# Rescheduling of Vector engine work in the attention phase: key reordering and inversion of the softmax sums

A Trainium2 kernel in raw Bass, reviewed for correctness before it was run.

## The reference

~~~python
import numpy as np
import jax
import jax.numpy as jnp
def _softmax(x, axis=-1):
    return jax.nn.softmax(x, axis=axis)
def _gelu(x):
    return jax.nn.gelu(x, approximate=True)
def _silu(x):
    return jax.nn.silu(x)
def _sigmoid(x):
    return jax.nn.sigmoid(x)
def _layernorm(x, axis=-1, eps=1e-05):
    m = jnp.mean(x, axis=axis, keepdims=True)
    v = jnp.var(x, axis=axis, keepdims=True)
    return (x - m) / jnp.sqrt(v + eps)
def _scatter_add(tgt, idx, src, axis=0):
    return tgt.at[idx].add(src)
def _segment_sum(src, seg, n):
    return jax.ops.segment_sum(src, seg, n)
kernel_name = 'mk_prb_d1_jaxref_r8_ec6bf3'
def setup_inputs(seed: int=0):
    np.random.seed(seed)
    _w = jnp.asarray
    def _L0_attn_setup():
        import jax, jax.numpy as jnp
        import numpy as np
        import math
        EMB = 128
        HEADS = 16
        B, S = (2, 256)
        key = jax.random.key(seed)
        k_x, k_wq, k_bq, k_wu, k_bu = jax.random.split(key, 5)
        lim = 1.0 / math.sqrt(EMB)
        x = jax.random.normal(k_x, (B, S, EMB), dtype=jnp.float32)
        wq = jax.random.uniform(k_wq, (EMB, EMB), jnp.float32, -lim, lim)
        bq = jax.random.uniform(k_bq, (EMB,), jnp.float32, -lim, lim)
        wu = jax.random.uniform(k_wu, (EMB, EMB), jnp.float32, -lim, lim)
        bu = jax.random.uniform(k_bu, (EMB,), jnp.float32, -lim, lim)
        return {'x': x, 'wq': wq, 'bq': bq, 'wu': wu, 'bu': bu}
    _L0_attn_in = _L0_attn_setup()
    def _L0_ffn_setup():
        import jax, jax.numpy as jnp
        import numpy as np
        D_IN, D_HID = (128, 512)
        def _ternary(key, shape):
            return jax.random.randint(key, shape, -1, 2).astype(jnp.float32)
        def _tlin(x, w, s):
            return jnp.einsum('bsi,oi->bso', x, w) * s
        key = jax.random.key(seed)
        ks = jax.random.split(key, 12)
        inv = lambda fan: 1.0 / np.sqrt(fan).astype(np.float32)
        return {'x': jax.random.normal(ks[0], (4, 256, D_IN), dtype=jnp.float32), 'w1_w': _ternary(ks[1], (D_HID, D_IN)), 'w1_s': jax.random.uniform(ks[2], (D_HID,), dtype=jnp.float32) * inv(D_IN), 'w2_w': _ternary(ks[3], (D_HID, D_IN)), 'w2_s': jax.random.uniform(ks[4], (D_HID,), dtype=jnp.float32) * inv(D_IN), 'h1_w': _ternary(ks[5], (D_HID, D_HID)), 'h1_s': jax.random.uniform(ks[6], (D_HID,), dtype=jnp.float32) * inv(D_HID), 'h2_w': _ternary(ks[7], (D_HID, D_HID)), 'h2_s': jax.random.uniform(ks[8], (D_HID,), dtype=jnp.float32) * inv(D_HID), 'w3_w': _ternary(ks[9], (D_IN, D_HID)), 'w3_s': jax.random.uniform(ks[10], (D_IN,), dtype=jnp.float32) * inv(D_HID)}
    _L0_ffn_in = _L0_ffn_setup()
    _d = {'L0_attn_x': _L0_attn_in['x'], 'L0_attn_wq': _L0_attn_in['wq'], 'L0_attn_bq': _L0_attn_in['bq'], 'L0_attn_wu': _L0_attn_in['wu'], 'L0_attn_bu': _L0_attn_in['bu'], 'L0_ffn_w1_w': _L0_ffn_in['w1_w'], 'L0_ffn_w1_s': _L0_ffn_in['w1_s'], 'L0_ffn_w2_w': _L0_ffn_in['w2_w'], 'L0_ffn_w2_s': _L0_ffn_in['w2_s'], 'L0_ffn_h1_w': _L0_ffn_in['h1_w'], 'L0_ffn_h1_s': _L0_ffn_in['h1_s'], 'L0_ffn_h2_w': _L0_ffn_in['h2_w'], 'L0_ffn_h2_s': _L0_ffn_in['h2_s'], 'L0_ffn_w3_w': _L0_ffn_in['w3_w'], 'L0_ffn_w3_s': _L0_ffn_in['w3_s']}
    _x0 = _d['L0_attn_x']
    _d['L0_attn_x'] = jax.random.normal(jax.random.fold_in(jax.random.key(seed), 1), (32, 256, 128), dtype=_x0.dtype)
    del _x0
    return _d
def reference(L0_attn_x, L0_attn_wq, L0_attn_bq, L0_attn_wu, L0_attn_bu, L0_ffn_w1_w, L0_ffn_w1_s, L0_ffn_w2_w, L0_ffn_w2_s, L0_ffn_h1_w, L0_ffn_h1_s, L0_ffn_h2_w, L0_ffn_h2_s, L0_ffn_w3_w, L0_ffn_w3_s):
    def _L0_attn_ref(x, wq, bq, wu, bu):
        import jax, jax.numpy as jnp
        import numpy as np
        import math
        EMB = 128
        HEADS = 16
        B, S = (2, 256)
        b, s, emb = x.shape
        hd = emb // HEADS
        q = jnp.einsum('bse,oe->bso', x, wq) + bq
        qh = q.reshape(HEADS, b, s, hd)
        kh = qh
        vh = qh
        scale = 1.0 / math.sqrt(emb)
        scores = jnp.einsum('hbqd,hbkd->hbqk', qh, kh) * scale
        attn = jax.nn.softmax(scores, axis=-1)
        out = jnp.einsum('hbqk,hbkd->hbqd', attn, vh)
        out = out.reshape(b, s, emb)
        return jnp.einsum('bse,oe->bso', out, wu) + bu
    def _L0_ffn_ref(x, w1_w, w1_s, w2_w, w2_s, h1_w, h1_s, h2_w, h2_s, w3_w, w3_s):
        import jax, jax.numpy as jnp
        import numpy as np
        D_IN, D_HID = (128, 512)
        def _ternary(key, shape):
            return jax.random.randint(key, shape, -1, 2).astype(jnp.float32)
        def _tlin(x, w, s):
            return jnp.einsum('bsi,oi->bso', x, w) * s
        h = jax.nn.silu(_tlin(x, w1_w, w1_s)) * _tlin(x, w2_w, w2_s)
        h = jax.nn.gelu(_tlin(h, h1_w, h1_s), approximate=False)
        h = jax.nn.gelu(_tlin(h, h2_w, h2_s), approximate=False)
        return _tlin(h, w3_w, w3_s)
    x = L0_attn_x
    xn = _layernorm(x, axis=-1)
    x = x + _L0_attn_ref(xn, L0_attn_wq, L0_attn_bq, L0_attn_wu, L0_attn_bu) + _L0_ffn_ref(xn, L0_ffn_w1_w, L0_ffn_w1_s, L0_ffn_w2_w, L0_ffn_w2_s, L0_ffn_h1_w, L0_ffn_h1_s, L0_ffn_h2_w, L0_ffn_h2_s, L0_ffn_w3_w, L0_ffn_w3_s)
    return x
_drawn_inputs = setup_inputs
def setup_inputs(seed=0):
    import zlib
    import numpy as np
    out = dict(_drawn_inputs(seed))
    spreads = {}
    factors = {}
    for name, (base, spread) in spreads.items():
        noise = np.random.default_rng([zlib.crc32(name.encode()), seed]).standard_normal(out[name].shape)
        drawn = base * np.exp(spread * noise) if base else spread * noise
        out[name] = jnp.asarray(drawn.astype(out[name].dtype))
    for name, factor in factors.items():
        out[name] = (out[name] * factor).astype(out[name].dtype)
    return out
~~~

## The kernel before

This version passed the check below.

Parts that the change does not touch are left out, as marked.

~~~python
from contextlib import ExitStack
import numpy as np
import concourse.bass as bass
from concourse import mybir
from concourse.alu_op_type import AluOpType as ALU
F32 = mybir.dt.float32
F32R = mybir.dt.float32r
BF16 = mybir.dt.bfloat16
I32 = mybir.dt.int32
ACT = mybir.ActivationFunctionType
AX = mybir.AxisListType
BATCH, SEQ, EMB, HID = 32, 256, 128, 512
TOKENS = BATCH * SEQ
P = 128
HEADS = 16
HD = EMB // HEADS
NJ = EMB // HD
HEAD_TOK = SEQ // NJ
POS = SEQ
EPS = 1e-5
SCORE_SCALE = 1.0 / float(np.sqrt(EMB))
TT = 512
SUB = TT // P
KB = HID // P
PAIRS = TOKENS // (2 * TT)
HF_RING = 4
LAG = 3
OPS = 3 * 2 * KB
FF_SLOTS = 3
# ... lines 30 to 32 left out
WCOLS = W3 + KB * P
SECTIONS = (WQ, H1), (H1, H2), (H2, WCOLS)
SCALES, BIAS_Q, BIAS_U, IDENT, WU = 0, 4 * KB + 1, 4 * KB + 2, 4 * KB + 3, 4 * KB + 3 + P
SMALL = WU + P
AT = 256
NB = AT // HEAD_TOK
A_TILES = TOKENS // AT
COLG = 4
GROUPS = NB // COLG
KEY_PARTS, DVE_PARTS = 4, 3
NBUF = 4
CHUNKS = POS // P
PARTS_OF_KEYS, PARTS_OF_QUERIES = (0, 1, 2, 0, 1, 2, 0, 1), (0, 1, 0, 1, 2, 1, 2, 0)
ROWS = len(PARTS_OF_KEYS) * HD
SHIFT_AT = 96
SHIFT_PARTS = 2
PV_ROWS = 32
def runs(parts):
    found = []
    for place, part in enumerate(parts):
        if found and part == found[-1][1] + found[-1][2]:
            found[-1][2] += 1
        else:
            found.append([place, part, 1])
    return found
KEY_LOADS, QUERY_LOADS = runs(PARTS_OF_KEYS), runs(PARTS_OF_QUERIES)
KEYS_LOADED, QUERIES_LOADED = 16 * len(KEY_LOADS), 16 * len(QUERY_LOADS)
# ... lines 60 to 64 left out
class Tile:
# ... lines 66 to 71 left out
    def laps(self, ring):
        return self.lap * (NBUF // ring) + self.at // ring
    def exists(self):
        return not isinstance(self.lap, int) or 0 <= self.number() < A_TILES
    def past(self, n):
# ... lines 77 to 80 left out
def feed_forward(nc, io, mem, sem):
# ... lines 82 to 88 left out
    FREE = 2
# ... lines 90 to 97 left out
    def by_pool(k):
        return k < 2 * KB and k % 2 == 1
    def low_made(wait, p, k):
        pool_made = sum(by_pool(i) for i in range(k))
# ... lines 102 to 107 left out
    with nc.Block() as block:
# ... lines 109 to 178 left out
        def _(dve):
# ... lines 180 to 225 left out
            def pair_of_tiles(p, more):
                for u in range(2):
                    for b in range(KB):
# ... lines 229 to 232 left out
                        nc.vector.scalar_tensor_tensor(out=hf[:, k % HF_RING], in0=ps_ff[:, slot, 1], scalar=scales[:, KB + b:KB + b + 1],
                                                       in1=silu_out[:, k % 2], op0=ALU.mult, op1=ALU.mult).then_inc(sem["gated"], 1)
                        if k >= LAG and not by_pool(k - LAG):
                            lo_part(p, k - LAG, 0, (k - LAG) // KB, (k - LAG) % KB)
                for k in range(2 * KB - LAG, 2 * KB):
# ... lines 238 to 279 left out
        def _(act):
# ... lines 281 to 316 left out
            def pair_of_tiles(p, more):
# ... lines 318 to 327 left out
                for u in range(2):
                    for b in range(KB):
                        gelu(p, 2, u, b)
                    if more and u == 0:
                        q_out(p + 1)
            high_weights(0)
# ... lines 334 to 366 left out
                        terms = [(w, a) for w in parts for a in (xn_hi, xn_lo)]
                        for n, (w, a) in enumerate(terms):
                            last = nc.tensor.matmul(ps_ff[:, j % FF_SLOTS, half], w[:, at + b * P:at + (b + 1) * P], a[:, u],
                                                    start=(n == 0), stop=(n == len(terms) - 1))
                    last.then_inc(sem["up_done"], 1)
            def hidden(p, layer, u, parts):
                at = (None, H1, H2)[layer]
                h_ready(pe, p, 8 * (layer - 1) + KB * (u + 1))
                for b in range(KB):
                    j = 8 + 4 * (layer - 1) + 2 * u + b // 2
                    if b % 2 == 0:
                        slot_is_free(pe, p, j)
                    terms = [(w, h, i) for i in range(KB) for w in parts for h in (h_hi, h_lo)]
                    for n, (w, h, i) in enumerate(terms):
                        c = at + i * HID + b * P
                        last = nc.tensor.matmul(ps_ff[:, j % FF_SLOTS, b % 2], w[:, c:c + P], h[:, (layer - 1) % 2, u, i],
                                                start=(n == 0), stop=(n == len(terms) - 1))
                    last.then_inc(sem["hidden_done"], 1)
            def down(p, u, parts):
                j = 16 + u
                slot_is_free(pe, p, j)
                h_ready(pe, p, 16 + KB * (u + 1))
                terms = [(w, h, i) for i in range(KB) for w in parts for h in (h_hi, h_lo)]
                for n, (w, h, i) in enumerate(terms):
                    c = W3 + i * P
                    last = nc.tensor.matmul(ps_ff[:, j % FF_SLOTS, 0], w[:, c:c + P], h[:, 0, u, i],
                                            start=(n == 0), stop=(n == len(terms) - 1))
                last.then_inc(sem["down_done"], 1)
            def pair_of_tiles(p, more, parts):
                up(p, 0, parts)
                up(p, 1, parts)
                hidden(p, 1, 0, parts)
                hidden(p, 1, 1, parts)
                if more:
                    transposes(p + 1, False)
                hidden(p, 2, 0, parts)
                if more:
                    q_product(p + 1)
                hidden(p, 2, 1, parts)
                down(p, 0, parts)
                down(p, 1, parts)
            def all_pairs(parts):
                with pe.Fori(0, PAIRS - 1) as p:
                    pair_of_tiles(p, True, parts)
                pair_of_tiles(PAIRS - 1, False, parts)
            transposes(0, True)
            pe.wait_ge(sem["w_hi_done"], 1)
            pe.wait_ge(sem["w_split"], 1)
            q_product(0)
            pe.wait_ge(sem["lo_max_ready"], len(SECTIONS))
            pe.wait_ge(sem["ones_ready"], 1)
            nc.tensor.matmul(ps_ff[0:1, 0, 0, 0:len(SECTIONS)], mem["ones"][:], mem["lo_max"][:], start=True, stop=True).then_inc(sem["lo_sum_ready"], 1)
            pe.wait_ge(sem["w_split"], 2)
            pe.wait_ge(sem["w_split_pool"], 1)
            pe.wait_ge(sem["flag_ready"], 2)
            general = pe.value_load(mem["flag"][0:1, 0:1])
            with pe.If(general != 0):
                all_pairs((w_hi, w_lo))
            with pe.Else():
                all_pairs((w_hi,))
FF_SEMS = ("sp_passed pool_passed dve_passed w_loaded0 w_loaded1 w_loaded2 w_hi_done w_split w_split_pool lo_max_ready lo_sum_ready flag_ready const_set ones_ready small_loaded "
           "xT_loaded x_loaded0 x_loaded1 stats_done moments_done var_ready rstd_ready sub_normed transposed "
           "xn_hi_done xn_lo_done q_product q_first q_rest_ready q_second q_third q_stored0 q_stored1 up_done silu_done "
           "gated hidden_done gelu_full h_hi_done h_lo_done h_lo_pool down_done ff_added").split()
ONES_BY_DVE = 2
POOL_FILLS = (1, 2, 4, 6)
MAX_FREE = 4
EXP_FREE = PV_FREE = PROJ_FREE = Y_FREE = 2
SHIFT_DMAS = 16 * SHIFT_PARTS * CHUNKS
def steps(engine, step):
    loops = (A_TILES - 5) // NBUF
    for t in range(-2, 2):
        step(Tile(0, t))
    with engine.Fori(0, loops) as lap:
        for at in range(2, 2 + NBUF):
            step(Tile(lap, at))
    for t in range(2 + NBUF * loops, A_TILES + 2):
        step(Tile(0, t))
def max_bank(k):
    return k % 3 if k < NB - 1 else 1
def max_bank_before(k):
    return max(i for i in range(-NB, k) if max_bank(i % NB) == max_bank(k))
def back(t, group):
    return (t, group) if group >= 0 else (t + -1, group + GROUPS)
def attention(nc, io, mem, sem):
    qk, qq, v_aug, probs = mem["qk"], mem["qq"], mem["v_aug"], mem["probs"]
    ps_max, ps_exp, ps_pv, ps_misc = mem["ps_max"], mem["ps_exp"], mem["ps_pv"], mem["ps_misc"]
    row_max, neg_max, shift_part = mem["row_max"], mem["neg_max"], mem["shift_part"]
    o_stage, o_feat, y_sum = mem["o_stage"], mem["o_feat"], mem["y_sum"]
    JC = NJ // CHUNKS
    with nc.Block() as block:
        @block.sync
        def _(sp):
            def load_keys(n):
                if n.past(2):
                    wait_alone(sp, sem["keys_by_dve"], DVE_PARTS * (n.number() - 1), sem["sp_passed"])
                    wait_alone(sp, sem["keys_by_act"], (KEY_PARTS - DVE_PARTS) * (n.number() - 1), sem["sp_passed"])
                for row, part, many in KEY_LOADS:
                    sp.dma_start(mem["k_raw"][row * HD:(row + many) * HD, n.at % 2], q_rows(io, n, part, many)).then_inc(sem[f"k_loaded{n.at % 2}"], 16)
            def load_queries(n):
                if n.past(NBUF):
                    wait_alone(sp, sem["exp_mm"], NB * (n.number() - NBUF + 1), sem["sp_passed"])
                for row, part, many in QUERY_LOADS:
                    sp.dma_start(qq[row * HD:(row + many) * HD, n.at % NBUF], q_rows(io, n, part, many)).then_inc(sem[f"q_loaded{n.at % NBUF}"], 16)
            def store_shift(n):
                cols = bass.ds(n.number() * AT, AT)
                wait_alone(sp, sem["shift_ready"], n.number() + 1, sem["sp_passed"])
                for c in range(CHUNKS):
                    for part in range(SHIFT_PARTS):
                        to = io["shift_rows"][part, c * JC:(c + 1) * JC, cols].rearrange("j (b t) -> b j t", t=HEAD_TOK)
                        sp.dma_start(to, shift_part[c * NB:(c + 1) * NB, n.at % 2, part].rearrange("b (j t) -> b j t", t=HEAD_TOK)
                                     ).then_inc(sem["shift_stored"], 16)
            def load_shift(n):
                cols = bass.ds(n.number() * AT, AT)
                wait_alone(sp, sem["shift_stored"], SHIFT_DMAS * (n.number() + 1), sem["sp_passed"])
                sp.dma_start(qq[SHIFT_AT:SHIFT_AT + SHIFT_PARTS, n.at % NBUF], io["shift_rows"][:, :, cols]).then_inc(sem[f"shift_set{n.at % 2}"], 16)
            def read_features(n):
                b, groups = n.at % 2, io["o_rows"][bass.ds(n.number() * COLG, COLG)]
                wait_alone(sp, sem[f"o_written{b}"], 16 * (n.laps(2) + 1), sem["sp_passed"])
                wait_alone(sp, sem["projected"], PROJ_FREE + n.number() - 1, sem["sp_passed"])
                for w in range(2):
                    rows = groups[:, w * HD:(w + 1) * HD].rearrange("g d (j c) -> (d j) g c", j=NJ)
                    sp.dma_start(o_feat[:, b, w].rearrange("p (g c) -> p g c", g=COLG), rows).then_inc(sem[f"o_read{b}"], 16)
            def step(t):
                if (t + 3).exists() and (t + 3).past(2):
                    load_keys(t + 3)
                if (t + 1).exists():
                    store_shift(t + 1)
                if (t + 3).exists():
                    load_queries(t + 3)
                if (t + 1).exists():
                    load_shift(t + 1)
                if (t + -1).exists():
                    read_features(t + -1)
                n = t + -2
                if n.exists():
                    wait_alone(sp, sem["y_done"], Y_FREE + n.number() + 1, sem["sp_passed"])
                    cols = bass.ds(n.number() * AT, AT)
                    sp.dma_start(io["out"][:, cols], y_sum[:, cols]).then_inc(sem["y_stored"], 16)
            load_queries(Tile(0, 0))
            steps(sp, step)
            wait_alone(sp, sem["y_stored"], 16 * A_TILES, sem["sp_passed"])
        @block.gpsimd
        def _(pool):
            for n in range(ONES_BY_DVE):
                pool.memset(qq[ROWS:P, n].rearrange("p j t -> p (j t)"), 0.0).then_inc(sem["rows_set"], 1)
                wait_alone(pool, sem["rows_set"], n + 1, sem["pool_passed"])
            pool.memset(v_aug[:].rearrange("p n c v -> p (n c v)"), 0.0).then_inc(sem["v_set"], 1)
            wait_alone(pool, sem["v_set"], 1, sem["pool_passed"])
            pool.memset(v_aug[:, :, :, HD:2 * HD], 1.0).then_inc(sem["v_set"], 1)
            wait_alone(pool, sem["v_set"], 2, sem["pool_passed"])
            for n in range(ONES_BY_DVE, NBUF):
                pool.memset(qk[ROWS:P, n].rearrange("p b c -> p (b c)"), 1.0).then_inc(sem["rows_set"], 1)
                wait_alone(pool, sem["rows_set"], POOL_FILLS[n] - 1, sem["pool_passed"])
                pool.memset(qq[ROWS:P, n].rearrange("p j t -> p (j t)"), 0.0).then_inc(sem["rows_set"], 1)
                wait_alone(pool, sem["rows_set"], POOL_FILLS[n], sem["pool_passed"])
            def second_part(n):
                wait_alone(pool, sem["shift_first"], n.number() + 1, sem["pool_passed"])
                nc.gpsimd.tensor_tensor(shift_part[:, n.at % 2, 1], neg_max[:], shift_part[:, n.at % 2, 0], ALU.subtract).then_inc(sem["shift_ready"], 1)
            def write_rows(n):
                b = n.at % 2
                wait_alone(pool, sem["pv_out"], PV_FREE + GROUPS * (n.number() + 1), sem["pool_passed"])
                to = io["o_rows"][bass.ds(n.number() * COLG, COLG)].rearrange("g r c -> (g r) c")
                pool.dma_start(to, o_stage[:, b].rearrange("p j s t -> p (j s t)")).then_inc(sem[f"o_written{b}"], 16)
            def divide_by_sum(n):
                b = n.at % 2
                wait_alone(pool, sem["sum_inverted"], 4 * (n.number() + 1), sem["pool_passed"])
                nc.gpsimd.tensor_tensor(o_feat[:, b, 0], o_feat[:, b, 0], o_feat[:, b, 1], ALU.mult).then_inc(sem["o_normed"], 1)
            def step(t):
                if (t + 1).exists():
                    second_part(t + 1)
                if (t + -1).exists():
                    write_rows(t + -1)
                if (t + -2).exists():
                    divide_by_sum(t + -2)
            steps(pool, step)
        @block.vector
        def _(dve):
            dve.sem_inc(sem["max_done"], MAX_FREE)
            dve.sem_inc(sem["y_done"], Y_FREE)
            def keys_in_order(n, part):
                if part == 0:
                    dve.wait_ge(sem[f"k_loaded{n.at % 2}"], KEYS_LOADED * (n.laps(2) + 1))
                    if n.past(4):
                        dve.wait_ge(sem["exp_mm"], NB * (n.number() - 3))
                bs = slice(part * NB // KEY_PARTS, (part + 1) * NB // KEY_PARTS)
                src = mem["k_raw"][:, n.at % 2].rearrange("p j (b t) -> p b j t", t=HEAD_TOK)[:, bs]
                nc.vector.tensor_copy(qk[0:ROWS, n.at % NBUF, bs].rearrange("p b (j t) -> p b j t", t=HEAD_TOK), src).then_inc(sem["keys_by_dve"], 1)
            for part in range(DVE_PARTS):
                keys_in_order(Tile(0, 0), part)
            for n in range(ONES_BY_DVE):
                dve.memset(qk[ROWS:P, n].rearrange("p b c -> p (b c)"), 1.0).then_inc(sem["ones_set"], 1)
            def step(t):
                n, old = t + 2, t + -2
                for k in range(NB):
                    if n.exists():
                        at = block_of(k)
                        dve.wait_ge(sem["max_mm"], NB * n.number() + k + 1)
                        nc.vector.tensor_reduce(out=row_max[:, n.at % 2, :, at], in_=ps_max[:, max_bank(k)].rearrange("p (c q) -> p c q", q=POS),
                                                axis=AX.X, op=ALU.max).then_inc(sem["max_done"], 1)
                    if k in (5, 9, 11) and (t + 3).exists():
                        keys_in_order(t + 3, (5, 9, 11).index(k))
                    if old.exists() and k in (2, 4, 6, 8):
                        b, cols = old.at % 2, slice((k - 2) // 2 * AT // 4, k // 2 * AT // 4)
                        if k == 2:
                            dve.wait_ge(sem[f"o_read{b}"], 32 * (old.laps(2) + 1))
                        nc.vector.reciprocal(o_feat[:, b, 1, cols], o_feat[:, b, 1, cols]).then_inc(sem["sum_inverted"], 1)
                    if old.exists() and k == 12:
                        dve.wait_ge(sem["projected"], PROJ_FREE + old.number() + 1)
                        to = y_sum[:, bass.ds(old.number() * AT, AT)]
                        nc.vector.scalar_tensor_tensor(out=to, in0=ps_misc[:, (t.at + 1) % 2, 0:AT], scalar=mem["bias_u"][:, 0:1], in1=to,
                                                       op0=ALU.add, op1=ALU.add).then_inc(sem["y_done"], 1)
            steps(dve, step)
        @block.scalar
        def _(act):
            act.sem_inc(sem["exp_done"], EXP_FREE)
            act.sem_inc(sem["pv_out"], PV_FREE)
            def keys_in_order(n, part):
                if part == DVE_PARTS:
                    act.wait_ge(sem[f"k_loaded{n.at % 2}"], KEYS_LOADED * (n.laps(2) + 1))
                    if n.past(4):
                        act.wait_ge(sem["exp_mm"], NB * (n.number() - 3))
                bs = slice(part * NB // KEY_PARTS, (part + 1) * NB // KEY_PARTS)
                src = mem["k_raw"][:, n.at % 2].rearrange("p j (b t) -> p b j t", t=HEAD_TOK)[:, bs]
                nc.scalar.activation(qk[0:ROWS, n.at % NBUF, bs].rearrange("p b (j t) -> p b j t", t=HEAD_TOK), src, ACT.Copy).then_inc(sem["keys_by_act"], 1)
            def values_out(n):
                if not n.past(NBUF):
                    act.wait_ge(sem["v_set"], 2)
                act.wait_ge(sem["max_mm"], NB * (n.number() + 1))
                src = ps_misc[:, n.at % 2, 0:NB * CHUNKS * HD].rearrange("p (c v) -> p c v", v=HD)
                nc.scalar.activation(v_aug[:, n.at % NBUF, :, 0:HD], src, ACT.Copy).then_inc(sem["v_done"], 1)
            def shift_out(n):
                b = n.at % 2
                act.wait_ge(sem["max_turned"], n.number() + 1)
                if n.past(1):
                    act.wait_ge(sem["shift_ready"], n.number())
                if n.past(2):
                    act.wait_ge(sem["shift_stored"], SHIFT_DMAS * (n.number() - 1))
                src = ps_misc[0:CHUNKS * NB, (n.at + 0) % 2, 0:P]
                nc.scalar.activation(neg_max[:], src, ACT.Copy, scale=-1.0)
                nc.scalar.activation(shift_part[:, b, 0], src, ACT.Copy, scale=-1.0).then_inc(sem["shift_first"], 1)
            def pv_out(n, s):
                done = GROUPS * n.number() + s
                act.wait_ge(sem["pv_mm"], PV_FREE + done + 1)
                if s == 0 and n.past(2):
                    act.wait_ge(sem[f"o_written{n.at % 2}"], 16 * n.laps(2))
                nc.scalar.activation(o_stage[:, n.at % 2, :, s], ps_pv[:, 0:POS].rearrange("p (j t) -> p j t", t=HEAD_TOK),
                                     ACT.Copy).then_inc(sem["pv_out"], 1)
            def step(t):
                for k in range(NB):
                    s = k // COLG
                    m, group = back(t, s - 2)
                    if k % COLG == 0 and m.exists():
                        pv_out(m, group)
                    if t.exists():
                        act.wait_ge(sem["exp_mm"], NB * t.number() + k + 1)
                        if k % COLG == 0:
                            act.wait_ge(sem["pv_mm"], PV_FREE + GROUPS * t.number() + s - 1)
                        nc.scalar.activation(probs[:, k % (2 * COLG)], ps_exp[:, k % 2], ACT.Exp, scale=SCORE_SCALE).then_inc(sem["exp_done"], 1)
                    if k == 0 and (t + 1).exists():
                        values_out(t + 1)
                    if k == 2 and (t + 1).exists():
                        shift_out(t + 1)
                    if k == 9 and (t + 3).exists():
                        keys_in_order(t + 3, DVE_PARTS)
            keys_in_order(Tile(0, 0), DVE_PARTS)
            steps(act, step)
        @block.tensor
        def _(pe):
            pe.sem_inc(sem["pv_mm"], PV_FREE)
            pe.sem_inc(sem["projected"], PROJ_FREE)
            pe.wait_ge(sem["pick_loaded"], 16)
            def keys(n, k, c, rows):
                return qk[0:rows, n.at % NBUF, block_of(k), c * P:(c + 1) * P]
            def queries(n, k, rows):
                at = block_of(k) * HEAD_TOK
                return qq[0:rows, n.at % NBUF, :, at:at + HEAD_TOK]
            def scores(n, k, rows, bank, values=None):
                for c in range(CHUNKS):
                    if values is not None:
                        col = (CHUNKS * k + c) * HD
                        nc.tensor.matmul(values[:, col:col + HD], keys(n, k, c, SHIFT_AT), mem["pick"][:], start=True, stop=True)
                    last = nc.tensor.matmul(bank[:, c * POS:(c + 1) * POS], keys(n, k, c, rows), queries(n, k, rows), start=True, stop=True)
                return last
            def weighted_values(n, s, c):
                done = GROUPS * n.number() + s
                if c == 0:
                    pe.wait_ge(sem["exp_done"], EXP_FREE + COLG * (done + 1))
                    pe.wait_ge(sem["pv_out"], PV_FREE + done)
                    if s == 0:
                        pe.wait_ge(sem["v_done"], n.number() + 1)
                for g in range(COLG):
                    k = COLG * s + g
                    last = nc.tensor.matmul(ps_pv[PV_ROWS * g:PV_ROWS * (g + 1), 0:POS], v_aug[:, n.at % NBUF, CHUNKS * k + c],
                                            probs[:, k % (2 * COLG), c * POS:(c + 1) * POS], start=(c == 0), stop=(c == CHUNKS - 1))
                if c == CHUNKS - 1:
                    last.then_inc(sem["pv_mm"], 1)
            def maxima(t, k):
                n = t + 2
                if k == 0:
                    if not n.past(NBUF):
                        pe.wait_ge(sem["ones_set"], min(n.number() + 1, ONES_BY_DVE))
                        pe.wait_ge(sem["rows_set"], POOL_FILLS[n.number()])
                    pe.wait_ge(sem["keys_by_dve"], DVE_PARTS * (n.number() + 1))
                    pe.wait_ge(sem["keys_by_act"], (KEY_PARTS - DVE_PARTS) * (n.number() + 1))
                    pe.wait_ge(sem[f"q_loaded{n.at % NBUF}"], QUERIES_LOADED * (n.laps(NBUF) + 1))
                    if t.past(0):
                        pe.wait_ge(sem["shift_first"], t.number() + 1)
                    if t.past(3):
                        pe.wait_ge(sem["y_done"], Y_FREE + t.number() - 2)
                pe.wait_ge(sem["max_done"], MAX_FREE + NB * n.number() + max_bank_before(k) + 1)
                scores(n, k, SHIFT_AT, ps_max[:, max_bank(k)], ps_misc[:, n.at % 2]).then_inc(sem["max_mm"], 1)
            def exponents(t, k):
                if k == 0:
                    pe.wait_ge(sem[f"shift_set{t.at % 2}"], 16 * (t.laps(2) + 1))
                pe.wait_ge(sem["exp_done"], EXP_FREE + NB * t.number() + k - 1)
                scores(t, k, P, ps_exp[:, k % 2]).then_inc(sem["exp_mm"], 1)
            def turn_maxima(n):
                pe.wait_ge(sem["max_done"], MAX_FREE + NB * (n.number() + 1))
                pe.wait_ge(sem["v_done"], n.number() + 1)
                nc.tensor.transpose(ps_misc[0:CHUNKS * NB, n.at % 2, 0:P], row_max[:, n.at % 2].rearrange("p c b -> p (c b)"),
                                    mem["ident"][:]).then_inc(sem["max_turned"], 1)
            def project(t):
                old = t + -2
                pe.wait_ge(sem["o_normed"], old.number() + 1)
                if (t + 1).exists():
                    pe.wait_ge(sem["shift_first"], t.number() + 2)
                pe.wait_ge(sem["y_done"], Y_FREE + old.number() - 1)
                nc.tensor.matmul(ps_misc[:, (t.at + 1) % 2, 0:AT], mem["wu"][:], o_feat[:, old.at % 2, 0], start=True, stop=True
                                 ).then_inc(sem["projected"], 1)
            def step(t):
                for k in range(0, NB, 2):
                    if (t + 2).exists():
                        maxima(t, k)
                    s, c = k // COLG, 1 - k % COLG // 2
                    m, group = back(t, s - 1 - c)
                    if m.exists():
                        weighted_values(m, group, c)
                    if (t + 2).exists():
                        maxima(t, k + 1)
                    if t.exists():
                        exponents(t, k)
                    if k == 2 and (t + 1).exists():
                        turn_maxima(t + 1)
                    if k == 10 and (t + -2).exists():
                        project(t)
                    if t.exists():
                        exponents(t, k + 1)
            steps(pe, step)
B_SEMS = ("pick_loaded ones_set rows_set v_set k_loaded0 k_loaded1 keys_by_dve keys_by_act q_loaded0 q_loaded1 q_loaded2 q_loaded3 max_mm max_done max_turned shift_first shift_ready "
          "shift_stored shift_set0 shift_set1 exp_mm exp_done pv_mm pv_out v_done o_written0 o_written1 o_read0 o_read1 "
          "sum_inverted o_normed projected y_done y_stored").split()
INPUTS = ("x", "xT", "weights", "small", "pick")
def build(nc, arrays):
    io = {n: nc.dram_tensor(f"in_{n}", arrays[f"in_{n}"].shape, mybir.dt.from_np(arrays[f"in_{n}"].dtype), kind="ExternalInput").ap()
          for n in INPUTS}
    io["out"] = nc.dram_tensor("out_T", (EMB, TOKENS), F32, kind="ExternalOutput").ap()
    io["q_parts"] = nc.dram_tensor("q_parts", (3, EMB, TOKENS), BF16, kind="Internal").ap()
    io["o_rows"] = nc.dram_tensor("o_rows", (A_TILES * COLG, PV_ROWS, NJ * GROUPS * HEAD_TOK), F32, kind="Internal").ap()
    io["shift_rows"] = nc.dram_tensor("shift_rows", (SHIFT_PARTS, NJ, TOKENS), BF16, kind="Internal").ap()
    with ExitStack() as both:
        def sbuf(stack, name, shape, dtype=F32):
            mem[name] = stack.enter_context(nc.sbuf_tensor(name, shape, dtype))
        def psum(stack, name, shape):
            mem[name] = stack.enter_context(nc.psum_tensor(name, shape, F32))
        mem = {}
        sbuf(both, "y_sum", [P, TOKENS])
        for name, shape, dtype in (("small", [P, SMALL], F32), ("k_raw", [ROWS, 2, NJ, AT], BF16), ("pick", [SHIFT_AT, HD], BF16)):
            sbuf(both, name, shape, dtype)
        for name, first, end in (("scales", SCALES, BIAS_Q), ("bias_q", BIAS_Q, BIAS_U), ("bias_u", BIAS_U, IDENT), ("ident", IDENT, WU), ("wu", WU, SMALL)):
            mem[name] = mem["small"][:, first:end]
        sem = {n: both.enter_context(nc.semaphore(n)) for n in FF_SEMS + B_SEMS}
        with ExitStack() as a:
            for name, shape, dtype in (
                    ("w_hi", [P, WCOLS], F32R), ("w_lo", [P, WCOLS], F32R), ("h_hi", [P, 2, 2, KB, TT], F32R), ("h_lo", [P, 2, 2, KB, TT], F32R),
                    ("hf", [P, HF_RING, TT], F32), ("silu_out", [P, 2, TT], F32), ("x_nat", [P, 2, SUB, P], F32), ("xn_nat", [P, 2, SUB, P], F32),
                    ("xn_hi", [P, 2, TT], F32R), ("xn_lo", [P, 2, TT], F32R), ("q_full", [P, 2, TT], F32), ("q_rest", [P, 2, TT], F32),
                    ("q_part", [P, 2, 3, TT], BF16), ("stats", [P, 2 * SUB, 6], F32), ("moments", [P, 2 * SUB, 2], F32),
                    ("var_eps", [P, 2 * SUB], F32), ("rstd", [P, 2 * SUB], F32), ("minus_half", [P, 2 * SUB], F32),
                    ("ones", [P, 1], F32), ("lo_max", [P, len(SECTIONS)], F32), ("lo_any", [1, 1], F32), ("flag", [1, 1], I32)):
                sbuf(a, name, shape, dtype)
            psum(a, "ps_ff", [P, FF_SLOTS, 2, TT])
            psum(a, "ps_prep", [P, 2, TT])
            feed_forward(nc, io, mem, sem)
        with ExitStack() as b:
            for name, shape, dtype in (
                    ("qk", [P, NBUF, NB, POS], BF16), ("qq", [P, NBUF, NJ, AT], BF16), ("v_aug", [P, NBUF, NB * CHUNKS, PV_ROWS], F32),
                    ("probs", [P, 2 * COLG, CHUNKS * POS], F32), ("row_max", [P, 2, CHUNKS, NB], F32), ("neg_max", [CHUNKS * NB, P], F32),
                    ("shift_part", [CHUNKS * NB, 2, SHIFT_PARTS, P], BF16), ("o_stage", [P, 2, NJ, GROUPS, HEAD_TOK], F32),
                    ("o_feat", [P, 2, 2, AT], F32),):
                sbuf(b, name, shape, dtype)
            psum(b, "ps_max", [P, 3, 512])
            psum(b, "ps_exp", [P, 2, 512])
            psum(b, "ps_pv", [P, 512])
            psum(b, "ps_misc", [P, 2, 512])
            attention(nc, io, mem, sem)
def kernel(L0_attn_x, L0_attn_wq, L0_attn_bq, L0_attn_wu, L0_attn_bu, L0_ffn_w1_w, L0_ffn_w1_s, L0_ffn_w2_w, L0_ffn_w2_s,
           L0_ffn_h1_w, L0_ffn_h1_s, L0_ffn_h2_w, L0_ffn_h2_s, L0_ffn_w3_w, L0_ffn_w3_s):
    import concourse.bacc as bacc
    import ml_dtypes
    from concourse.bass_utils import run_bass_kernel_spmd
    def laid(a):
        return np.ascontiguousarray(np.asarray(a))
# ... lines 770 to 789 left out
~~~

## The change

In each attention step the Vector engine interleaves its row-maximum reductions with three key-reordering copies and four in-place reciprocals of the softmax row sums. The change moves the reciprocals to earlier places in the step, k = 2, 3, 5, 6, so that the Pool engine can start its normalising multiply sooner. The first key copy moves from k = 5 to k = 8 to make room. The number of copies, reciprocals and semaphore increments per tile stays the same.

~~~diff
--- before.py
+++ after.py
@@ -563,11 +563,11 @@
                         at = block_of(k)
                         dve.wait_ge(sem["max_mm"], NB * n.number() + k + 1)
                         nc.vector.tensor_reduce(out=row_max[:, n.at % 2, :, at], in_=ps_max[:, max_bank(k)].rearrange("p (c q) -> p c q", q=POS),
                                                 axis=AX.X, op=ALU.max).then_inc(sem["max_done"], 1)
-                    if k in (5, 9, 11) and (t + 3).exists():
-                        keys_in_order(t + 3, (5, 9, 11).index(k))
-                    if old.exists() and k in (2, 4, 6, 8):
+                    if k in (8, 9, 11) and (t + 3).exists():
+                        keys_in_order(t + 3, (8, 9, 11).index(k))
+                    if old.exists() and k in (2, 3, 5, 6):
                         b, cols = old.at % 2, slice((k - 2) // 2 * AT // 4, k // 2 * AT // 4)
                         if k == 2:
                             dve.wait_ge(sem[f"o_read{b}"], 32 * (old.laps(2) + 1))
                         nc.vector.reciprocal(o_feat[:, b, 1, cols], o_feat[:, b, 1, cols]).then_inc(sem["sum_inverted"], 1)
~~~

## The check

The check is the build for the chip, then a run in the instruction-level simulator with its race detector on. The run must end, and the outputs must be finite and agree with the reference within bounds. The ways it can end:

A. it passes
B. a data race: two accesses to the same memory (SBUF, PSUM or DRAM) that nothing orders, a PSUM bank conflict among them
C. a semaphore race: a wait that different increments can meet, or an increment or clear that is not ordered with a wait and can change what the wait sees
D. deadlock or hang: instructions wait on each other for ever, whether the build finds the cycle, the simulator stops, or the run times out
E. NaN or inf turns up in an output or on the way
F. wrong values: finite, but they differ from the reference by more than the check allows
G. a read of memory that was never written or still holds another tile's data, or an access out of bounds
H. the build refuses the kernel: no space, an operand or instruction that the hardware rules do not allow, or a check of the builder such as low-precision accumulation
I. the chip stops the program with an error

## The review, before the run

**Constants.** HEAD_TOK = 16, NB = 16, AT = 256, A_TILES = 32, CHUNKS = 2. A step has k = 0..15.

**Key copies at (8, 9, 11).** `(8, 9, 11).index(k)` still gives parts 0, 1, 2, so part 0 still performs the `k_loaded` and `exp_mm` waits first. The target `NB * (n.number() - 3)` with n = t+3 is NB·t, which concerns scores of earlier tiles. `keys_by_dve` still gains 3 per tile, before `maxima` of the next step needs it. The SP reload of `k_raw` waits on the same counts. Safe.

**Deadlock.** The `o_read` wait stays at k == 2 and `projected` at k == 12. The reciprocals only move earlier, behind the same wait. `sum_inverted` still rises by four per tile, so Pool's `4 * (n.number() + 1)` is met. No new cycle.

**Pool's multiply and the `o_feat` reload.** `divide_by_sum` starts after the fourth increment, and the reload waits on `projected`. Both orders are unchanged. Columns that no reciprocal touches are still DMA-written and ordered through `o_read`, so nothing is unwritten.

**Columns of the reciprocals: the place that deserves the least trust.** The slice is still `slice((k - 2) // 2 * AT // 4, k // 2 * AT // 4)`, which was written for k = 2, 4, 6, 8. With the new places:
- k = 2: 0 to 64
- k = 3: (1 // 2) = 0 and 3 // 2 = 1, so 0 to 64 again
- k = 5: 64 to 128
- k = 6: 128 to 192

Columns 192 to 256 are never inverted, and columns 0 to 64 are inverted twice.

**Ordering of the two reciprocals on 0:64.** The one at k = 3 reads and rewrites, in place, what the one at k = 2 wrote. Both run on the Vector engine. The only wait between them is `dve.wait_ge(sem["max_mm"], NB * n.number() + k + 1)` for k = 3.

PE produces that increment after `max_done` for `max_bank_before(3)`, which is block 0. The reduction of block 0 comes before the k = 2 reciprocal, so this wait proves nothing about that reciprocal. Its own increment goes to `sum_inverted`, which only Pool waits on, and only for all four. No semaphore path leads from the first reciprocal to the second.

For t = 30..33, n = t+2 does not exist. Then there is neither a wait nor a reduction between the two, and they issue back to back.

The Trainium skill page "VectorE: DVE Perf Modes" says the drain between operations does not make a same-engine read-after-write safe, and that a semaphore is one cure. It lists an intervening DVE operation as another cure on silicon, but that is not a semaphore order a race detector can use. The kernel appears to follow the semaphore rule elsewhere. `stats_done` and `moments_done` look like waits between dependent layer-norm steps on the Vector engine, although those lines are not shown. Pool waits on `v_set` between its two overlapping memsets of `v_aug`. Before the change the four slices were disjoint, so no such wait was needed. The first hit comes at t = 2, for old tile 0, long before any output is compared.

**Numerics if the hazard is not reported.** Columns 0:64 and 192:256 hold the sum itself, so Pool multiplies by the sum instead of dividing by it. Scores are small and there are 256 keys, so sums are likely in the hundreds and the error factor is the sum squared, tens of thousands. The result is finite but far outside any bound. A pass is therefore practically excluded; the question is which report comes first.

**Other checks.** PSUM banks, shapes, dtypes and allocation are unchanged. Sums are positive because they are of exponentials, so no inf is expected.

Chances: A 1%, B 63%, C 1%, D 1%, E 1%, F 32%, G 0.5%, H 0.3%, I 0.2%.

Forecast: B

## The result

The version failed with a data race.

~~~text
RaceCondition: Single-core race (core 0)
READ(o_feat) without proper synchronization with prior op WRITE(o_feat) which is DVE instruction #565, but this READ is only synchronized with DVE instructions through #562.
Prior Instruction I-3623 : DVE Reciprocal wait:S[o_read0]>=R[DVE_tmp_3620] out=[dt.float32@o_feat_set+256:[[1024, 128], [1, 64]]] in=[dt.float32@o_feat_set+256:[[1024, 128], [1, 64]]]  update:S[sum_inverted]++1
Current Instruction I-3628 : DVE Reciprocal out=[dt.float32@o_feat_set+256:[[1024, 128], [1, 64]]] in=[dt.float32@o_feat_set+256:[[1024, 128], [1, 64]]]  update:S[sum_inverted]++1
~~~

## The repair

A later version passed the same check. Against the failing version:

~~~diff
--- before.py
+++ after.py
@@ -558,26 +558,26 @@
                 dve.memset(qk[ROWS:P, n].rearrange("p b c -> p (b c)"), 1.0).then_inc(sem["ones_set"], 1)
             def step(t):
                 n, old = t + 2, t + -2
                 for k in range(NB):
                     if n.exists():
                         at = block_of(k)
                         dve.wait_ge(sem["max_mm"], NB * n.number() + k + 1)
                         nc.vector.tensor_reduce(out=row_max[:, n.at % 2, :, at], in_=ps_max[:, max_bank(k)].rearrange("p (c q) -> p c q", q=POS),
                                                 axis=AX.X, op=ALU.max).then_inc(sem["max_done"], 1)
-                    if k in (8, 9, 11) and (t + 3).exists():
-                        keys_in_order(t + 3, (8, 9, 11).index(k))
-                    if old.exists() and k in (2, 3, 5, 6):
+                    if k in (5, 7, 10) and (t + 3).exists():
+                        keys_in_order(t + 3, (5, 7, 10).index(k))
+                    if old.exists() and k in (2, 4, 6, 8):
                         b, cols = old.at % 2, slice((k - 2) // 2 * AT // 4, k // 2 * AT // 4)
                         if k == 2:
                             dve.wait_ge(sem[f"o_read{b}"], 32 * (old.laps(2) + 1))
                         nc.vector.reciprocal(o_feat[:, b, 1, cols], o_feat[:, b, 1, cols]).then_inc(sem["sum_inverted"], 1)
-                    if old.exists() and k == 12:
+                    if old.exists() and k == 13:
                         dve.wait_ge(sem["projected"], PROJ_FREE + old.number() + 1)
                         to = y_sum[:, bass.ds(old.number() * AT, AT)]
                         nc.vector.scalar_tensor_tensor(out=to, in0=ps_misc[:, (t.at + 1) % 2, 0:AT], scalar=mem["bias_u"][:, 0:1], in1=to,
                                                        op0=ALU.add, op1=ALU.add).then_inc(sem["y_done"], 1)
             steps(dve, step)
         @block.scalar
         def _(act):
             act.sem_inc(sem["exp_done"], EXP_FREE)
             act.sem_inc(sem["pv_out"], PV_FREE)
@@ -702,19 +702,19 @@
                     m, group = back(t, s - 1 - c)
                     if m.exists():
                         weighted_values(m, group, c)
                     if (t + 2).exists():
                         maxima(t, k + 1)
                     if t.exists():
                         exponents(t, k)
                     if k == 2 and (t + 1).exists():
                         turn_maxima(t + 1)
-                    if k == 10 and (t + -2).exists():
+                    if k == 12 and (t + -2).exists():
                         project(t)
                     if t.exists():
                         exponents(t, k + 1)
             steps(pe, step)
 B_SEMS = ("pick_loaded ones_set rows_set v_set k_loaded0 k_loaded1 keys_by_dve keys_by_act q_loaded0 q_loaded1 q_loaded2 q_loaded3 max_mm max_done max_turned shift_first shift_ready "
           "shift_stored shift_set0 shift_set1 exp_mm exp_done pv_mm pv_out v_done o_written0 o_written1 o_read0 o_read1 "
           "sum_inverted o_normed projected y_done y_stored").split()
 INPUTS = ("x", "xT", "weights", "small", "pick")
 def build(nc, arrays):
~~~

## Which parts matter

Each of these was run through the same check:

- only the part of the repair at lines 567 to 569 (from `if k in (8, 9, 11) and (t + 3).exists():`) of the failing version: passed the check
- only the part of the repair at lines 574 to 574 (from `if old.exists() and k == 12:`) of the failing version: failed with a data race, as before
- only the part of the repair at lines 711 to 711 (from `if k == 10 and (t + -2).exists():`) of the failing version: failed with a data race, as before

## Why

**The fault.** The change moved the reciprocals with `if old.exists() and k in (2, 3, 5, 6):` but kept the column arithmetic written for 2, 4, 6, 8: `slice((k - 2) // 2 * AT // 4, k // 2 * AT // 4)`. With AT = 256 the four places now give:

- k = 2: columns 0 to 64
- k = 3: columns 0 to 64 again, since 1 // 2 = 0 and 3 // 2 = 1
- k = 5: columns 64 to 128
- k = 6: columns 128 to 192

The first quarter is inverted twice and the last quarter never. Each reciprocal works in place, so the one at k = 3 reads what the one at k = 2 wrote.

**How the message arises.** `o_feat` holds 2 × 2 × 256 = 1024 elements per partition. Offset 256 with 64 elements is therefore buffer b = 0, second plane, columns 0 to 64. Both instructions in the message name exactly that range. The prior one carries the `o_read0` wait, which the code places only at k == 2, so the current one is the reciprocal at k = 3.

The Vector engine's only wait between the two is the one on `max_mm` for block 3. Before that matmul, PE waits on `max_done` for `max_bank_before(3)`. Block 3 uses bank 0, last used by block 0, so of Vector work the wait proves nothing later than the reduction of block 0.

The numbers agree. Counting back from the first reciprocal as #565, the reductions of blocks 2, 1 and 0 would be #564, #563 and #562. This holds if the tool counts only these engine instructions, a rule that is not printed. The first reciprocal's increment goes to `sum_inverted`, on which only Pool waits.

In code order the pair first occurs at t = 2, the first step where tile t − 2 exists. The message does not name the trip.

**What the repair does.** The part at lines 567 to 569 passed alone, so it is sufficient. It restores `k in (2, 4, 6, 8)`, which gives 0:64, 64:128, 128:192 and 192:256. These are disjoint and cover all of AT. That is a cure: no reciprocal reads another's output, and every sum is inverted once.

The same part also moves the key copies to `(5, 7, 10)`. The runs do not separate the two edits. By the code the key copies touch `k_raw` and `qk`, never `o_feat`, so the reciprocal line should be the one that counts (not run alone).

The moves to `k == 13` for the sum into `y_sum` and to `k == 12` for `project` each failed alone with a data race as before. Neither cures this fault.

**A silencer to avoid.** A Vector wait on `sum_inverted` before the second reciprocal should order the pair, but columns 0:64 would still be inverted twice and 192:256 never (not run). Keeping the new places would instead need the column index taken from the position in the list, as `keys_in_order` gets its part through `.index(k)` (not run).

**Not settled.** The run stopped at the race, so the wrong output values were never measured.

## On a chip

Yes: by the code's arithmetic, even with perfect ordering Pool would multiply columns 0:64 and 192:256 by the sum instead of its inverse, giving wrong values without an error (not run). The missing order is a further hazard at t = 30 to 33, where no reduction separates the two reciprocals: the Trainium skill's "VectorE: DVE Perf Modes" reports stale same-engine reads on trn2 without a semaphore, and says one intervening Vector operation removes them; the reduction is such an operation in the other steps.

## The review in hindsight

The review was right. The deciding step was evaluating the unchanged slice at each new k, which gave "k = 3: (1 // 2) = 0 and 3 // 2 = 1, so 0 to 64 again". The second step was following the only intervening wait back through PE to `max_bank_before(3)` and finding block 0. That is consistent with the message's gap from #565 to #562.

It also separated the order of reports correctly: by the code's arithmetic the values would be wrong as well, but the run stopped at a pair of reciprocals, before any output was compared.

It rightly did not count the reduction at k = 3 as an ordering, although the skill page lists an intervening operation as a cure on silicon.

One estimate was given without its bound. For the sums "likely in the hundreds", the row maximum is subtracted before the exponential, so 256 keys bound each sum by roughly 256, which agrees with the estimate. The forecast did not rest on it.

## What to carry to other kernels

When work inside a loop is moved to other trip indices, evaluate every expression that still uses the index at each new value, and check that the resulting slices are disjoint and cover the whole range. The number of increments can stay right while the slices overlap, so matching semaphore counts prove nothing about coverage. Two in-place Vector operations on one range need a semaphore path from the first to the second, or an explicit drain between them, even though one engine runs both; trace a wait that lies between them back to what it proves. If the overlap itself is the mistake, correct the index rather than add a wait.
